# A change to a kernel

A Trainium2 kernel in raw Bass. Each change is traced through the code before it is run; then its result is given, and at the end why.

## The inputs

From the reference program:

~~~python
kernel_name = 'mk_pixart_resid_d1_seqx_r2_c351b1'
~~~

The reference program's inputs, by name, type and shape:

~~~text
x: float32 [8, 512, 512]
ctx_1024: float32 [8, 512, 512]
condB_pt: float32 [8]
_lenS2: int32 [8]
L0_xcond_W_a: float32 [512, 512]
L0_xcond_W_c: float32 [512, 1024]
L0_ffn_slot_init: float32 [64, 512]
L0_ffn_w1: float32 [1024, 256]
L0_ffn_b1: float32 [256]
L0_ffn_w2: float32 [256, 64]
L0_ffn_b2: float32 [64]
L0_ffn_tau: float32 [1]
L0_ffn_Wih: float32 [1536, 512]
L0_ffn_Whh: float32 [1536, 512]
L0_ffn_bih: float32 [1536]
L0_ffn_bhh: float32 [1536]
L0_ffn_wq: float32 [512, 128]
L0_ffn_bq: float32 [128]
L0_ffn_wk: float32 [512, 128]
L0_ffn_bk: float32 [128]
L0_ffn_wv: float32 [512, 512]
L0_ffn_bv: float32 [512]
L0_ffn_ln_g: float32 [512]
L0_ffn_ln_b: float32 [512]
L0_ffn_wvp: float32 [512, 512]
L0_ffn_bvp: float32 [512]
L0_ffn_wo: float32 [512, 512]
L0_ffn_bo: float32 [512]
~~~

## The kernel

This version passes the check below. Parts that the changes do not touch are left out, as marked.

~~~python
from contextlib import ExitStack
import concourse.bass as bass
from concourse import mybir
import numpy as np
F32, F32R, I32 = mybir.dt.float32, mybir.dt.float32r, mybir.dt.int32
ALU, ACT, AX = mybir.AluOpType, mybir.ActivationFunctionType, mybir.AxisListType
P = 128
NB, T, D = 8, 512, 512
KC = D // P
TPB = T // P
NT = NB * TPB
NPAIR = NB // 2
NS, TOPK = 64, 8
DQ, DH = D // 4, D // 2
HC = DH // P
GC = 3 * KC
REACH = 16.0
DEV = 128.0
WIN = 34
UNI, WS = WIN, WIN + 2
WG = 3
NG = -(-NB // WG)
WP = WG * WS
MASKED = 1.0e30
EPS = 1e-5
VECS = (("b1", HC), ("bih", GC), ("bhh", GC), ("bq", 1), ("bk", 1), ("ln_g", KC), ("ln_b", KC), ("bvp", KC))
SLOTS = NB * NS
HALF = D // 2
XW = HALF + 2
# ... lines 30 to 33 left out
TOPK_STEP = [TPB * b + 9 for b in range(NB - 1)] + [TPB * NB + 5]
SLOT_STEP = [TPB * b + 12 for b in range(NB)]
# ... lines 36 to 44 left out
def wait(eng, sem, value):
    if value > 0:
        eng.wait_ge(sem, value)
def live(t, lo=0, hi=NT):
    return lo <= t < hi
def program(nc, d):
# ... lines 51 to 56 left out
    def place(name, shape, dt, where):
        size = int(np.prod(shape[1:])) * 4
        at = cursor[where]
# ... lines 60 to 62 left out
    X = place("X", [P, NT, 2, XW], F32, "x")
# ... lines 64 to 71 left out
    GW_hi = place("GW_hi", [P, KC, WS + D], F32R, "a1")
    GW_lo = place("GW_lo", [P, KC, WS + D], F32R, "a1")
    EW3 = place("EW3", [WP, NB, D], F32R, "a1")
# ... lines 75 to 95 left out
    th = place("th", [P, D], F32, "a2")
# ... lines 97 to 101 left out
    hT_hi = place("hT_hi", [P, 2, KC, P], F32R, "a2")
    hT_lo = place("hT_lo", [P, 2, KC, P], F32R, "a2")
# ... lines 104 to 109 left out
    Wc2_raw = place("Wc2_raw", [P, KC, D], F32, "early")
    w1_raw = place("w1_raw", [P, KC, DH], F32, "early")
    w1b = place("w1b", [P, KC, DH], F32, "early")
# ... lines 113 to 122 left out
    at = place("at", [P, NPAIR, P], F32, "b2")
# ... lines 124 to 145 left out
    alT = place("alT", [P, NPAIR * TPB, P], F32, "keep")
    region("c4", cursor["keep"])
    SV = place("SV", [P, NPAIR, D], F32, "c4")
    siT = place("siT", [P, KC, SLOTS], F32, "keep")
# ... lines 150 to 153 left out
    ident = place("ident", [P, P], F32, "keep")
    ones = place("ones", [P, P], F32, "keep")
    first = place("first", [P, P], F32R, "keep")
    region("cm", cursor["keep"])
    cmean = place("cmean", [P, P], F32, "cm")
    A2 = place("A2", [P, 2, TPB, 2 * NS], F32, "keep")
    slotT = place("slotT", [P, KC, NS], F32, "keep")
    w2s = place("w2s", [P, HC, NS], F32, "keep")
    rows = place("rows", [P, D], F32, "keep")
    madd_r = place("madd_r", [P, NB * WS], F32R, "keep")
    bpr = rows[32:33, :]
    def small(name, cols, dt=F32, rows=P):
        return place(name, [rows, cols], dt, "keep")
    neghalf, half = small("neghalf", 4), small("halfmask", 2)
    st1, mr1 = small("st1", 6), place("mr1", [P, 4, 2], F32, "keep")
# ... lines 169 to 175 stand in the diff
    m8 = place("m8", [P, TPB, 8], F32, "keep")
    lgs, lsub, kept = (place(n, [P, TPB, NS], F32, "keep") for n in ("lgs", "lsub", "kept"))
    ksum, krec, kr = small("ksum", TPB), small("krec", TPB), small("kr", TPB)
    den, rden, sin = small("den", 1), small("rden", 1), small("sin", HALF)
    b2s = small("b2s", NS)
    hb, slotmean, itau, brz = small("hb", HC), small("slotmean", KC), small("itau", 1), small("brz", GC)
    wsum, wneg = small("wsum", KC), small("wneg", KC)
    nmax4, asum4, arec4 = (small(n, NPAIR) for n in ("nmax4", "asum4", "arec4"))
    stb, mrb, veb = (small(n, w) for n, w in (("stb", 6), ("mrb", 2), ("veb", 1)))
    vecs = small("vecs", sum(n for _, n in VECS))
    starts = np.cumsum([0] + [n for _, n in VECS]).tolist()
    b1, bih, bhh, bq, bk, lng, lnb, bvp = (vecs[:, a:a + n] for a, (_, n) in zip(starts, VECS))
# ... lines 188 to 207 left out
    EW_lo = place("EW_lo", [WP, NG, D], F32R, "ew")
    encf = place("encf", [P, TPB, P], F32, "ew")
    region("ew", cursor["ew"])
    ridx = place("ridx", [1, NB * WS], F32, "ew")
    assert cursor["ew"] <= persist_start + NPAIR * TPB * P * 4 + KC * SLOTS * 4
    region("c2", at_of("xhT"))
    OST = 8
    ost = place("ost", [P, OST, D], F32, "c2")
    region("c7", at_of("xT") + 2 * SLOTS * 4)
    stage = place("stage", [P, 2, TPB, P], F32, "c7")
# ... lines 218 to 231 stand in the diff
        return a.rearrange("p (h n) -> p h n", h=2)
    def dev_of(t):
        return X[:, t, 0, HALF + 1:HALF + 2]
    sems = {}
    def S(name):
        if name not in sems:
            sems[name] = ctx.enter_context(nc.semaphore("s_" + name))
        return sems[name]
    def bc(ap, n, axis):
        shape = list(ap.shape)
        return ap.unsqueeze(axis).broadcast_to(shape[:axis] + [n] + shape[axis:])
    def late(buf):
        return buf[:, 0, :].rearrange("p (c b s) -> p c b s", c=KC, s=NS)
    def mm3(pe, out, w_hi, w_lo, m_hi, m_lo, start, stop):
        pe.matmul(out, w_hi, m_hi, start=start, stop=False)
        pe.matmul(out, w_lo, m_hi, start=False, stop=False)
        return pe.matmul(out, w_hi, m_lo, start=False, stop=stop)
# ... lines 249 to 251 left out
    def chunks(name, lo=0, n=KC):
# ... lines 253 to 255 left out
    def _(sp):
        def x_load(t):
            sp.dma_start(tile_x(t), x_v[:, t, :, :]).then_inc(S(f"x_in{t % 4}"), 16)
        def xT_load(t):
            sp.dma_start(xT[:, t % 4, :, :], xT_v[:, :, t * P:(t + 1) * P]).then_inc(S(f"xT_in{t % 4}"), 16)
        for dst, src in ((win[:, :], d["win"]), (winrow[:, :], d["winrow"]), (leni[:, :], d["len"])):
            sp.dma_start(dst, src).then_inc(S("in_win"), 16)
# ... lines 263 to 266 left out
        sp.dma_start(Wc1T[:, :, :], chunks("WcT")).then_inc(S("in_wc1"), 16)
        sp.dma_start(Wc2_raw[:, :, :], chunks("WcT", KC)).then_inc(S("in_wc2"), 16)
# ... lines 269 to 271 left out
        sp.dma_start(w1_raw[:, :, :], chunks("w1")).then_inc(S("in_w1"), 16)
        sp.dma_start(w1b[:, :, :], chunks("w1", KC)).then_inc(S("in_w1"), 16)
        sp.dma_start(WvpT[:, :, :], chunks("WvpT")).then_inc(S("in_wo"), 16)
        sp.dma_start(Wo[:, :, :], chunks("wo")).then_inc(S("in_wo"), 16)
        sp.dma_start(WhhT[:, :, :], chunks("WhhT")).then_inc(S("in_whh"), 16)
        sp.wait_ge(S("flag"), 1)
        f = sp.value_load(flag[0:1, 0:1], min_val=0, max_val=NB)
        with sp.If(f > 0):
            with sp.Fori(0, NB * KC) as i:
                sp.wait_ge(S("u_read"), i + 1)
                b, c = i // KC, i % KC
                src = d["enc"].rearrange("(b l p) (c n) -> p b c l n", p=P, l=TPB, c=KC)
                sp.dma_start(encf[:, :, :], src[:, bass.ds(b, 1), bass.ds(c, 1), :, :]).then_inc(S("u_in"), 16)
        sp.wait_ge(S("ew"), 2 * NG)
        for bb in range(WG):
            for k, part in enumerate((EW_hi, EW_hi, EW_lo)):
                n = min(NG, -(-(NB - bb) // WG))
                sp.dma_start(EW3[k * WS:(k + 1) * WS, bb:bb + WG * (n - 1) + 1:WG, :].bitcast(F32),
                             part[bb * WS:(bb + 1) * WS, 0:n, :].bitcast(F32)).then_inc(S(f"ew3_{bb}"), 16)
        for t in range(4, NT):
            if t == 4:
                sp.wait_ge(S("g_mm"), KC)
            if t == 7:
                sp.wait_ge(S("ew_mm"), NG)
            if t == 11:
# ... lines 297 to 302 stand in the diff
        sp.wait_ge(S("cx"), NT)
        for c in range(KC):
            part = slice(3 * c * P, 3 * (c + 1) * P)
            sp.dma_start(WihT[:, :, part], chunks("WihT")[:, :, part]).then_inc(S(f"in_wih{c}"), 16)
        sp.dma_start(Wq[:, :, :], chunks("wq")).then_inc(S("in_qk"), 16)
        sp.dma_start(Wk[:, :, :], chunks("wk")).then_inc(S("in_qk"), 16)
        sp.dma_start(Wv[:, :, :], chunks("wv")).then_inc(S("in_v"), 16)
        sp.dma_start(bvr[:, :], d["bv"].broadcast_to([P, D])).then_inc(S("in_v"), 16)
        sp.dma_start(blockmask[:, :], d["blockmask"]).then_inc(S("in_v"), 16)
        for t in range(NT):
            sp.wait_ge(S("o"), t + 1)
            sp.dma_start(o_v[:, t, :], ost[:, t % OST, :]).then_inc(S(f"out{t % OST}"), 16)
        for i in range(OST):
            sp.wait_ge(S(f"out{i}"), 16 * (NT // OST))
    @block.gpsimd
    def _(pool):
        done = [0]
        def link(ins):
            done[0] += 1
            ins.then_inc(S("scale"), 1)
            pool.wait_ge(S("scale"), done[0])
        pool.memset(ident[:, :], 0.0).then_inc(S("zero"), 1)
        pool.memset(first[:, :].bitcast(F32), 0.0).then_inc(S("zero"), 1)
# ... lines 326 to 328 left out
        pool.memset(madd_r[:, :].bitcast(F32), 0.0).then_inc(S("const"), 1)
        pool.memset(cmean[:, :], -1.0 / D).then_inc(S("const"), 1)
# ... lines 331 to 339 left out
        for g in range(NG):
            pool.indirect_dma_start(encw[:, g, :], None, d["enc"],
                                    bass.IndirectOffsetOnAxis(ap=rowi[0:WP, g:g + 1], axis=0)).then_inc(S("encw"), 16)
        def keys(b):
            at = slice(b * WS, (b + 1) * WS)
            pool.tensor_copy(GW_hi[:, :, 0:WS], G_hi[:, :, at]).then_inc(S("keys"), 1)
            pool.tensor_copy(GW_lo[:, :, 0:WS], G_lo[:, :, at]).then_inc(S("keys"), 1)
        def scales1(t, n=2):
            pool.wait_ge(S("ag1"), t + n)
            c = slice(t % 4, t % 4 + n)
            wait(pool, S("sd1"), t // 2)
            link(pool.tensor_scalar(ve1[:, 0:n], mr1[:, c, 1], EPS, None, ALU.add))
            link(pool.tensor_tensor(rr1[:, c], ve1[:, 0:n], neghalf[:, 0:n], ALU.pow))
            pool.tensor_tensor(sd1[:, c], ve1[:, 0:n], rr1[:, c], ALU.mult).then_inc(S("sd1"), 1)
        def low_x(t):
            pool.wait_ge(S("hh"), t + 1)
            pool.tensor_tensor(hT_lo[:, t % 2, :, :], xT[:, t % 4, :, :], hT_hi[:, t % 2, :, :].bitcast(F32),
                               ALU.subtract).then_inc(S("hl"), 1)
        def residual(r):
            pool.wait_ge(S("th"), r + 1)
            pool.tensor_tensor(tile_x(r), tile_x(r), halves(th[:, :]), ALU.add).then_inc(S("x2"), 1)
        def scales2(r):
            pool.wait_ge(S("ag2"), r + 1)
            wait(pool, S("ms2"), r)
            link(pool.tensor_scalar(ve2[:, :], mr2[:, 1:2], EPS, None, ALU.add))
            pool.tensor_tensor(r2all[:, r:r + 1], ve2[:, :], neghalf[:, 0:1], ALU.pow).then_inc(S("rs2"), 1)
            pool.wait_ge(S("rs2"), r + 1)
            wait(pool, S("xn"), r)
            pool.tensor_scalar(nm2[:, :], mr2[:, 0:1], r2all[:, r:r + 1], -1.0, ALU.mult, ALU.mult).then_inc(S("nm2"), 1)
            link(pool.tensor_tensor(mr2[:, 1:2], ve2[:, :], r2all[:, r:r + 1], ALU.mult))
            pool.tensor_copy(X[:, r, :, HALF:XW], bc(mr2[:, :], 2, 1)).then_inc(S("ms2"), 1)
        def step(s):
# ... lines 372 to 379 stand in the diff
                scales1(s + 2)
            if s % TPB == TPB - 1 and live(s // TPB + 1, 0, NB):
# ... lines 382 to 387 stand in the diff
        for s in range(NT + 1):
            step(s)
        for c in range(KC):
            pool.wait_ge(S("gn"), c + 1)
            wait(pool, S("snt"), c - 1)
            pool.tensor_tensor(gd[:, c % 2, 0:EN].rearrange("p (b s) -> p b s", s=NS), bc(slotT[:, c, :], EB, 1),
                               gn[:, c % 2, 0:EN].rearrange("p (b s) -> p b s", s=NS), ALU.subtract).then_inc(S("gd"), 1)
        pool.wait_ge(S("gn"), 2 * KC)
        pool.wait_ge(S("snt"), KC)
        for b in range(NB - EB):
            pool.tensor_tensor(late(gd)[:, :, b, :], slotT[:, :, :], late(gn)[:, :, b, :], ALU.subtract).then_inc(S("gd"), 1)
# ... lines 399 to 402 left out
        for g in range(NPAIR):
            for par in range(2):
                pool.wait_ge(S("al_hi"), 2 * g + par + 1)
                pool.tensor_tensor(al_lo[:, par, :, :], stage[:, par, :, :], al_hi[:, par, :, :].bitcast(F32),
                                   ALU.subtract).then_inc(S("al_lo"), 1)
    @block.vector
    def _(v):
        count = {}
        def link(ins, name):
            count[name] = count.get(name, 0) + 1
            ins.then_inc(S(name), 1)
            v.wait_ge(S(name), count[name])
        def stats1(t):
            v.wait_ge(S(f"x_in{t % 4}"), 16 * (t // 4 + 1))
            wait(v, S("ag1"), t)
            link(v.bn_stats(st1[:, :], tile_x(t)), "stat")
            wait(v, S("sd1"), (t - 4) // 2 + 1)
            v.bn_aggr(mr1[:, t % 4, :], st1[:, :]).then_inc(S("ag1"), 1)
# ... lines 421 to 455 left out
        for c in range(KC):
            v.wait_ge(S("encT"), c + 1)
            v.tensor_copy(encWT[:, c, :], banks[c][:, 0:NG * WP]).then_inc(S("encWT"), 1)
        v.wait_ge(S("encWT"), KC)
        v.wait_ge(S("gall"), 1)
        with v.If(f > 0):
            v.sem_inc(S("u_out"), 1)
            with v.Fori(0, NB * KC) as i:
                v.wait_ge(S("u_mm"), i + 1)
                v.tensor_copy(encWT[:, bass.ds(i % KC, 1), bass.ds((i // KC) * WS + UNI, 1)],
                              bc(banks[7][:, 0:1], 1, 1)).then_inc(S("u_out"), 1)
# ... lines 467 to 474 left out
        link(v.tensor_scalar(b2s[:, :], b2s[:, :], itau[:, :], None, ALU.mult), "rt")
        link(v.tensor_reduce(slotmean[:, :], slotT[:, :, :], AX.X, ALU.add), "rt")
        v.tensor_scalar(slotmean[:, :], slotmean[:, :], 1.0 / NS, None, ALU.mult).then_inc(S("slotmean"), 1)
        link(v.tensor_tensor(brz[:, 0:2 * KC], bih[:, 0:2 * KC], bhh[:, 0:2 * KC], ALU.add), "rt")
        link(v.tensor_copy(brz[:, 2 * KC:], bhh[:, 2 * KC:]), "rt")
        stats1(1)
        stats1(2)
        for c in range(KC):
            v.wait_ge(S("g_mm"), c + 1)
            src = banks[4 + c][:, 0:NB * WS]
# ... lines 485 to 491 stand in the diff
        link(v.tensor_scalar(gw[0:WP, :], gw[0:WP, :], geo[:, 1:2], None, ALU.max), "rt")
        for g in range(NG):
            v.wait_ge(S("ew_mm"), g + 1)
            link(v.tensor_scalar(EW_hi[:, g, :], banks[4 + g][0:WP, :], gw[0:WP, g:g + 1], None, ALU.mult), "ew")
# ... lines 496 to 502 stand in the diff
        g3 = lambda a: a.rearrange("p (j s) -> p j s", s=NS)
        b3 = lambda a: a.rearrange("p (b s) -> p b s", s=NS)
        def early_slots(s):
            if s in RZ_AT:
                c = RZ_AT.index(s)
                w = c % 2
                wait(v, S("snt"), c - 1)
                for gate, (dst, name) in enumerate(((gr, "gr_in"), (gz, "gz_in"))):
                    v.wait_ge(S("gi"), 3 * c + gate + 1)
                    v.tensor_tensor(b3(dst[:, w, 0:EN]), b3(RING[gate][:, 0:EN]),
                                    bc(ghT[:, gate * KC + c, :], EB, 1), ALU.add).then_inc(S(name), 1)
            if s in N_AT:
# ... lines 515 to 520 left out
                v.tensor_tensor(gn[:, w, 0:EN], RING[2][:, 0:EN], gn[:, w, 0:EN], ALU.add).then_inc(S("gn_in"), 1)
            if s in NEW_AT:
# ... lines 523 to 527 left out
                v.scalar_tensor_tensor(SnT[:, c, 0:EN], gz[:, w, 0:EN], 0.5, gn[:, w, 0:EN], ALU.mult, ALU.add).then_inc(S("snt"), 1)
        def extras(s):
            if s == BIAS_STEP + 1:
                v.wait_ge(S("bp_mm"), 1)
                v.tensor_tensor(bpr, H1[32:33, :], bpr, ALU.add).then_inc(S("bp"), 1)
            if s == GATES_STEP + GATES_A:
                v.wait_ge(S("gh_mm"), GATES_A)
                v.tensor_tensor(ghT[:, 0:8, :], g3(SI[:, :]), bc(brz[:, 0:8], NS, 2), ALU.add).then_inc(S("gh"), 1)
            if s == GATES_STEP + GATES_A + 1:
                v.wait_ge(S("gh_mm"), GATES_A + 1)
                link(v.tensor_tensor(ghT[:, 8:12, :], g3(SI[:, 0:256]), bc(brz[:, 8:12], NS, 2), ALU.add), "rt")
                v.tensor_scalar(ghT[:, 8:12, :], ghT[:, 8:12, :], 0.5, None, ALU.mult).then_inc(S("gh"), 1)
        def low_xh(r):
            v.wait_ge(S("xhh"), r + 1)
            dst = slice(r % TPB * P, r % TPB * P + P)
            v.tensor_tensor(xhT_lo[:, :, dst], trX[:, :].rearrange("p (c n) -> p c n", c=KC),
# ... lines 544 to 552 stand in the diff
            wait(v, S("ms2"), r)
            v.bn_aggr(mr2[:, :], st2[:, :]).then_inc(S("ag2"), 1)
# ... lines 555 to 568 stand in the diff
                for q in range(TPB):
                    v.max(m8[:, q, :], lgs[:, q, :]).then_inc(S("m8"), 1)
            if part == 1:
                v.wait_ge(S("m8"), TPB * (b + 1))
                v.tensor_tensor(lsub[:, :, :], lgs[:, :, :], bc(m8[:, :, 0], NS, 2), ALU.subtract).then_inc(S("ls"), 1)
                for q in range(TPB):
                    v.match_replace(kept[:, q, :], m8[:, q, :], lgs[:, q, :], -3.0e38).then_inc(S("mr"), 1)
            if part == 2:
# ... lines 577 to 584 left out
                wait(v, S("si"), TPB * (b - 2))
                if b // 2 >= 2:
                    v.wait_ge(S("tt"), b // 2 - 1)
                v.tensor_tensor(A2[:, b // 2 % 2, :, par * NS:(par + 1) * NS], kept[:, :, :], bc(kr[:, :], NS, 2),
                                ALU.mult).then_inc(S("a2"), 1)
        def slot_inputs(b):
            v.wait_ge(S("si"), TPB * (b + 1))
            link(v.tensor_scalar(den[:, :], SI[:, HALF + 1:XW], 1e-8, None, ALU.add), "top")
            link(v.reciprocal(rden[:, :], den[:, :]), "top")
            wait(v, S("st"), b)
# ... lines 595 to 613 stand in the diff
                    if TOPK_STEP[b] + part == s:
# ... lines 615 to 620 stand in the diff
        for gate, (dst, name) in enumerate(((gr, "gr_in"), (gz, "gz_in"))):
            v.wait_ge(S("gi_late"), gate + 1)
            v.wait_ge(S("snt"), KC)
            for b in range(NB - EB):
                v.tensor_tensor(late(dst)[:, :, b, :], l4(LATE[gate])[:, :, b, :], ghT[:, gate * KC:(gate + 1) * KC, :],
                                ALU.add).then_inc(S(name), 1)
        v.wait_ge(S("gr"), KC + 1)
        for b in range(NB - EB):
            link(v.scalar_tensor_tensor(late(gn)[:, :, b, :], late(gr)[:, :, b, :], 1.0, ghT[:, 2 * KC:3 * KC, :],
                                        ALU.add, ALU.mult), "zl")
        v.wait_ge(S("gi_late"), 3)
        v.tensor_tensor(gn[:, 0, :], LATE[2], gn[:, 0, :], ALU.add).then_inc(S("gn_in"), 1)
        v.wait_ge(S("in_v"), 48)
        def scores(lo, hi, n):
# ... lines 635 to 637 left out
            v.tensor_reduce(nmax4[:, lo:hi], sc[:, lo:hi, :], AX.X, ALU.max, negate=True).then_inc(S("smx"), 1)
        def weights(lo, hi, n):
            v.wait_ge(S("sex"), hi)
            link(v.reciprocal(arec4[:, lo:hi], asum4[:, lo:hi]), "soft")
            v.tensor_tensor(at[:, lo:hi, :], at[:, lo:hi, :], bc(arec4[:, lo:hi], P, 2), ALU.mult).then_inc(S("satt"), 1)
        def weights_turned(lo, hi, n):
            v.wait_ge(S("satT"), n)
            v.tensor_copy(atT[:, lo:hi, :], s3(banks[4])[:, lo:hi, :]).then_inc(S("atT"), 1)
        def values(g):
            v.wait_ge(S("v"), g + 1)
            v.tensor_tensor(V[:, g, :], VB[g % 2], bvr[:, :], ALU.add).then_inc(S("vs"), 1)
# ... lines 649 to 708 left out
    def _(act):
        done = [0]
        def link(ins):
            done[0] += 1
            ins.then_inc(S("act_prep"), 1)
            act.wait_ge(S("act_prep"), done[0])
# ... lines 715 to 719 left out
        act.activation(gw[0:WP, :], wcl[0:WP, :], ACT.Exp, scale=-1.0 / DEV).then_inc(S("gw"), 1)
# ... lines 721 to 726 left out
        for c in range(KC):
            act.activation(WaT[:, c, :], WaT[:, c, :], ACT.Identity, bias=wneg[:, c:c + 1]).then_inc(S("wa"), 1)
        def high_x(t):
            act.wait_ge(S(f"xT_in{t % 4}"), 16 * (t // 4 + 1))
            wait(act, S("gwd"), t - 1)
            act.copy(hT_hi[:, t % 2, :, :], xT[:, t % 4, :, :]).then_inc(S("hh"), 1)
        def early_slots(s):
            if s in RZ_AT:
                c = RZ_AT.index(s)
                for buf, name in ((gr, "gr"), (gz, "gz")):
                    act.wait_ge(S(name + "_in"), c + 1)
                    act.activation(buf[:, c % 2, 0:EN], buf[:, c % 2, 0:EN], ACT.Tanh, scale=0.5).then_inc(S(name), 1)
            if s in N_AT:
                c = N_AT.index(s)
                act.wait_ge(S("gn_in"), c + 1)
                act.activation(gn[:, c % 2, 0:EN], gn[:, c % 2, 0:EN], ACT.Tanh,
                               bias=bih[:, 2 * KC + c:2 * KC + c + 1]).then_inc(S("gn"), 1)
        def high_xh(r):
            act.wait_ge(S("t2"), r + 1)
            b, h = r // TPB, r % TPB // 2
            wait(act, S("w1"), 4 * (b - 1) + 2 * h + 2 if b else 0)
            dst = slice(r % TPB * P, r % TPB * P + P)
            act.copy(xhT_hi[:, :, dst], trX[:, :].rearrange("p (c n) -> p c n", c=KC)).then_inc(S("xhh"), 1)
# ... lines 750 to 761 stand in the diff
            act.activation(halves(xh[:, :]), tile_x(r), ACT.Identity, bias=nm2[:, :], scale=r2all[:, r:r + 1]).then_inc(S("xn"), 1)
# ... lines 763 to 769 stand in the diff
                wait(act, S("lg"), b)
                for o in range(HC):
# ... lines 772 to 799 stand in the diff
                act.copy(Wp[:, s, :], HB[s % 2]).then_inc(S("wp"), 1)
# ... lines 801 to 806 stand in the diff
            for i, (dst, bias) in enumerate(((qT, bq), (kT, bk))):
                act.wait_ge(S("qk"), n + i + 1)
                act.activation(dst[:, lo:hi], banks[i][:, lo:hi], ACT.Identity, bias=bias[:, :]).then_inc(S("qkT"), 1)
        def exps(lo, hi, n):
            act.wait_ge(S("smx"), n)
            for g in range(lo, hi):
                act.activation(at[:, g, :], sc[:, g, :], ACT.Exp, bias=nmax4[:, g:g + 1],
                               accum_out=asum4[:, g:g + 1]).then_inc(S("sex"), 1)
        for buf, name in ((gr, "gr"), (gz, "gz")):
            act.wait_ge(S(name + "_in"), KC + NB - EB)
            act.activation(buf[:, 0, :], buf[:, 0, :], ACT.Tanh, scale=0.5).then_inc(S(name), 1)
        act.wait_ge(S("gn_in"), KC + 1)
        for c in range(KC):
            act.activation(gn[:, 0, c * LN:(c + 1) * LN], gn[:, 0, c * LN:(c + 1) * LN], ACT.Tanh,
                           bias=bih[:, 2 * KC + c:2 * KC + c + 1]).then_inc(S("gn"), 1)
        query_key(0, EN, 0)
        act.wait_ge(S("bp_all"), 1)
        act.copy(bpb[:, :], VB[1]).then_inc(S("bpb"), 1)
        act.wait_ge(S("snt"), KC + 1)
        act.copy(Wp_hi[:, :, :], Wp[:, :, :]).then_inc(S("yhi"), 1)
# ... lines 827 to 829 left out
        def turned_y(g):
            act.wait_ge(S("ytr"), g + 1)
            wait(act, S("sv_mm"), g - 1)
            for c in range(KC):
                act.activation(ynT[:, g % 2, c, :], banks[g % 2][:, c * P:(c + 1) * P], ACT.Identity,
                               bias=lnb[:, c:c + 1], scale=lng[:, c:c + 1]).then_inc(S("ynT"), 1)
# ... lines 836 to 840 left out
        def alpha_tiles(g, par):
            b = 2 * g + par
            wait(act, S("oc"), TPB * (b - 1))
            act.activation(stage[:, par, :, :], alT[:, TPB * g:TPB * (g + 1), :], ACT.Copy,
                           scale=half[:, par:par + 1]).then_inc(S("stage"), 1)
# ... lines 846 to 865 left out
    def _(pe):
        pe.wait_ge(S("flag"), 1)
        f = pe.value_load(flag[0:1, 0:1], min_val=0, max_val=NB)
        pe.wait_ge(S("ident"), 1)
# ... lines 870 to 889 left out
        pe.wait_ge(S("wa"), KC)
        for c in range(KC):
            for k in range(KC):
                last = pe.matmul(banks[4 + c][:, 0:NB * WS], WaT[:, k, c * P:(c + 1) * P], encWT[:, k, 0:NB * WS],
                                 start=k == 0, stop=k == KC - 1)
# ... lines 895 to 901 stand in the diff
            pe.wait_ge(S("g_lo"), g + 1)
            for k in range(KC):
                last = pe.matmul(banks[4 + g][0:WP, :], encWT[:, k, g * WP:(g + 1) * WP], Wc1T[:, k, :],
                                 start=k == 0, stop=k == KC - 1)
            last.then_inc(S("ew_mm"), 1)
        pe.wait_ge(S("in_w1"), 32)
# ... lines 908 to 914 stand in the diff
            if s < KC:
                if s == 0 and not late:
                    pe.wait_ge(S("in_wo"), 32)
                    pe.wait_ge(S("ew"), 2 * NG)
                wait(pe, S("wp"), s - 1)
                half_k = KC // 2
                for k in range(half_k * late, half_k * (late + 1)):
                    last = pe.matmul(HB[s % 2], WvpT[:, k, s * P:(s + 1) * P], Wo[:, k, :], start=k == 0, stop=k == KC - 1)
                if late:
                    last.then_inc(S("wp_mm"), 1)
            if s == BIAS_STEP and late:
                pe.wait_ge(S("wp"), KC)
                for k in range(KC):
                    last = pe.matmul(H1[32:33, :], bvp[:, k:k + 1], Wo[:, k, :], start=k == 0, stop=k == KC - 1)
                last.then_inc(S("bp_mm"), 1)
            if GATES_STEP <= s <= GATES_STEP + GATES_A and late:
                i = s - GATES_STEP
                if i == 0:
                    pe.wait_ge(S("in_whh"), 16)
                n = 2 * KC // GATES_A if i < GATES_A else KC
                if i == GATES_A:
                    pe.wait_ge(S("gh"), 1)
                for g in range(n):
                    j = (i * n if i < GATES_A else 2 * KC) + g
                    at = j * NS % BANK
                    for k in range(KC):
                        last = pe.matmul(SI[:, at:at + NS], WhhT[:, k, j * P:(j + 1) * P], slotT[:, k, :],
                                         start=k == 0, stop=k == KC - 1)
                last.then_inc(S("gh_mm"), 1)
        def early_gates(s):
            for i in range(GC):
                if EARLY_AT[i] == s:
                    c, gate = i // 3, i % 3
                    pe.wait_ge(S(f"in_wih{c}"), 16)
                    if i == 0:
                        pe.wait_ge(S("siv"), EB)
                        pe.wait_ge(S("th"), NT)
                        pe.wait_ge(S("xl"), NT)
# ... lines 953 to 958 left out
        def first_layer(s, part):
            for b in range(NB):
                if s in W1_STEP[b]:
                    n = W1_STEP[b].index(s)
                    h, o = n // HC, n % HC
                    if not part:
                        pe.wait_ge(S("w1s"), 2)
                        pe.wait_ge(S("xl"), TPB * b + 2 * h + 2)
                        if b == 0:
                            pe.wait_ge(S("wp"), KC)
                            pe.wait_ge(S("hb"), 1)
# ... lines 970 to 975 stand in the diff
                                   c == 0, c == KC - 1)
                    if part:
                        last.then_inc(S("w1"), 1)
        def logits(b):
            pe.wait_ge(S("ge"), 4 * (b + 1))
            wait(pe, S("lgs"), b)
            for q in range(TPB):
                for o in range(HC):
                    last = pe.matmul(LG[:, q * NS:(q + 1) * NS], h1T[:, o, q * P:(q + 1) * P], w2s[:, o, :],
                                     start=o == 0, stop=o == HC - 1)
            last.then_inc(S("lg"), 1)
        def slot_sums(b, q):
            if q == 0:
                pe.wait_ge(S("a2"), b + 1)
                pe.wait_ge(S("gh"), 2)
                wait(pe, S("sin"), b)
            pe.wait_ge(S("ms2"), TPB * b + q + 1)
            al = A2[:, b // 2 % 2, q, b % 2 * NS:(b % 2 + 1) * NS]
            for h in range(2):
                last = pe.matmul(SI[h * NS:(h + 1) * NS, 0:XW], al, X[:, TPB * b + q, h, :], start=q == 0, stop=q == TPB - 1)
# ... lines 996 to 1063 stand in the diff
        pe.wait_ge(S("split"), 3)
        pe.wait_ge(S("mask"), 1)
        for s in range(STEPS):
            step(s)
        def query_key(lo, hi):
            for n, W in enumerate((Wq, Wk)):
                for k in range(KC):
                    last = pe.matmul(banks[n][:, lo:hi], W[:, k, :], SnT[:, k, lo:hi], start=k == 0, stop=k == KC - 1)
# ... lines 1072 to 1099 left out
        def y_turned(g):
# ... lines 1101 to 1103 left out
            for c in range(KC):
                last = pe.transpose(banks[g % 2][:, c * P:(c + 1) * P], yn[:, g % 2, c * P:(c + 1) * P], ident[:, :])
            last.then_inc(S("ytr"), 1)
        def values_of(g):
            pe.wait_ge(S("ylo"), g + 2)
            if g > 1:
                pe.wait_ge(S("sv"), g - 1)
            for c in range(KC):
                last = mm3(pe, VB[g % 2], ynT_hi[:, g % 2, c, :], ynT_lo[:, g % 2, c, :], Wp_hi[:, c, :], Wp_lo[:, c, :],
                           c == 0, c == KC - 1)
            last.then_inc(S("sv_mm"), 1)
        pe.wait_ge(S("te"), NPAIR)
        pe.wait_ge(S("bp"), 1)
        pe.matmul(VB[1], ones[32:33, :], bpr, start=True, stop=True).then_inc(S("bp_all"), 1)
        pe.wait_ge(S("siv"), NB)
        for gate in range(3):
            for c in range(KC):
                for k in range(KC):
                    last = pe.matmul(LATE[gate][:, c * LN:(c + 1) * LN], WihT[:, k, (3 * c + gate) * P:(3 * c + gate + 1) * P],
                                     siT[:, k, EN:], start=k == 0, stop=k == KC - 1)
            last.then_inc(S("gi_late"), 1)
        pe.wait_ge(S("snt"), KC)
        pe.wait_ge(S("in_qk"), 32)
        query_key(0, EN)
# ... lines 1128 to 1212 left out
~~~

## The check

Each version is built for the chip and then run in the instruction-level simulator with its race detector on. The run must end, and the outputs must be finite and agree with the reference within bounds. A version can fail by a data race, a semaphore race, a deadlock, NaN or inf, wrong values, a read of memory that it has not written, or a refusal by the build. The simulator fills memory that was never written with NaN and refuses most reads of bytes that still belong to an earlier tile.

## Change 1, to the kernel above

~~~diff
--- before.py
+++ after.py
@@ -169,7 +169,7 @@
     ve1, rr1, sd1 = small("ve1", 2), small("rr1", 4), small("sd1", 4)
     st2, mr2, ve2, nm2 = small("st2", 6), small("mr2", 2), small("ve2", 1), small("nm2", 1)
     r2all = small("r2all", NT)
-    negmax, nmr, e, ev, esum, erec = (small("negmax", 1), small("nmr", 1), small("e", WS), small("ev", WS),
+    negmax, nmr, e, ev, esum, erec = (small("negmax", 1), small("nmr", 1), small("e", WS), small("ev", 1),
                                       small("esum", 1), small("erec", 1))
     stack = small("stack", WP)
     aTs = small("aTs", P, F32R)
@@ -218,14 +218,16 @@
     BANK = 512
     psum = ctx.enter_context(nc.psum_tensor("psum", [P, 8 * BANK], F32))
     banks = [psum[:, i * BANK:(i + 1) * BANK] for i in range(8)]
-    trS, trX, OA, OB, H0, H1, LG, SI = banks
+    H0, H1, trX, SI = banks[4:]
     HB = (H0, H1)
-    CB = (OA, H0, H1, SI)
-    RING = (OA, OB, trX)
-    LATE, YB, VB = (H0, H1, SI), (H1, SI), (OB, LG)
+    LG = H1[:, 0:TPB * NS]
+    CB = (banks[2], H0, H1, SI)
+    RING = (banks[2], banks[3], banks[1])
+    LATE, YB, VB = (H0, H1, SI), (H1, SI), (banks[3], banks[6])
     SC = BANK - HALF - WS
-    OUT = psum[:, 3 * BANK - HALF:3 * BANK + HALF]
-    ATC = TPB * NS
+    OA, OB = (banks[0], banks[2]), (banks[1], banks[3])
+    OUT = [psum[:, (2 * w + 1) * BANK - HALF:(2 * w + 1) * BANK + HALF] for w in range(2)]
+    AT = [OB[w][0:WP, HALF:HALF + P] for w in range(2)]
     def tile_x(t):
         return X[:, t, :, 0:HALF]
     def halves(a):
@@ -297,6 +299,7 @@
                 sp.wait_ge(S("wp"), KC)
             if t == 19:
                 sp.wait_ge(S("gh_mm"), GATES_A + 1)
+            sp.wait_ge(S("ag1"), t - 3)
             x_load(t)
             sp.wait_ge(S("hl"), t - 3)
             xT_load(t)
@@ -372,8 +375,8 @@
             r = s - 1
             if live(r):
                 residual(r)
-            if live(s + 1):
-                low_x(s + 1)
+            if live(s + 2):
+                low_x(s + 2)
             if live(r):
                 scales2(r)
             if s % 2 == 0 and live(s + 2):
@@ -382,6 +385,7 @@
                 pool.wait_ge(S("sc"), s + 1)
                 keys(s // TPB + 1)
         low_x(0)
+        low_x(1)
         scales1(0)
         pool.wait_ge(S("g_lo"), KC)
         keys(0)
@@ -485,7 +489,7 @@
             link(v.tensor_copy(G_hi[:, c, :], src), "g")
             v.tensor_tensor(G_lo[:, c, :], src, G_hi[:, c, :].bitcast(F32), ALU.subtract).then_inc(S("g_lo"), 1)
         v.wait_ge(S("wm_mm"), 1)
-        link(v.tensor_tensor(Wc2_raw[:, :, :], Wc2_raw[:, :, :], bc(trS[:, :], KC, 1), ALU.add), "split")
+        link(v.tensor_tensor(Wc2_raw[:, :, :], Wc2_raw[:, :, :], bc(banks[0], KC, 1), ALU.add), "split")
         link(v.tensor_copy(GW_hi[:, :, WS:], Wc2_raw[:, :, :]), "split")
         link(v.tensor_tensor(GW_lo[:, :, WS:], Wc2_raw[:, :, :], GW_hi[:, :, WS:].bitcast(F32), ALU.subtract), "split")
         v.wait_ge(S("gw"), 1)
@@ -496,7 +500,7 @@
             link(v.scalar_tensor_tensor(EW_lo[:, g, :], banks[4 + g][0:WP, :], gw[0:WP, g:g + 1],
                                         EW_hi[:, g, :].bitcast(F32), ALU.mult, ALU.subtract), "ew")
         v.wait_ge(S("hb_mm"), 1)
-        v.tensor_tensor(hb[:, :], trX[:, 0:HC], b1, ALU.add).then_inc(S("hb"), 1)
+        v.tensor_tensor(hb[:, :], banks[3][:, 0:HC], b1, ALU.add).then_inc(S("hb"), 1)
         v.wait_ge(S("in_w1"), 32)
         link(v.tensor_copy(w1_hi[:, :, :], w1_raw[:, :, :]), "w1s")
         link(v.tensor_tensor(w1_lo[:, :, :], w1_raw[:, :, :], w1_hi[:, :, :].bitcast(F32), ALU.subtract), "w1s")
@@ -544,9 +548,9 @@
                             xhT_hi[:, :, dst].bitcast(F32), ALU.subtract).then_inc(S("xl"), 1)
         def scores_max(s):
             v.wait_ge(S("sc"), s + 1)
-            link(v.tensor_reduce(negmax[:, :], OA[:, SC:SC + WS], AX.X, ALU.max, negate=True), "soft")
+            link(v.tensor_reduce(negmax[:, :], OA[s % 2][:, SC:SC + WS], AX.X, ALU.max, negate=True), "soft")
             v.wait_ge(S("sd1"), s // 2 + 1)
-            v.tensor_tensor(nmr[:, :], negmax[:, :], rr1[:, s % 4:s % 4 + 1], ALU.mult).then_inc(S("nmr"), 1)
+            v.tensor_scalar(nmr[:, :], negmax[:, :], rr1[:, s % 4:s % 4 + 1], None, ALU.mult).then_inc(S("nmr"), 1)
         def stats2(r):
             v.wait_ge(S("x2"), r + 1)
             link(v.bn_stats(st2[:, :], tile_x(r)), "stat")
@@ -555,14 +559,14 @@
         def weights_of(s):
             v.wait_ge(S("ex"), s + 1)
             link(v.reciprocal(erec[:, :], esum[:, :]), "soft")
-            link(v.tensor_scalar(ev[:, :], e[:, :], erec[:, :], sd1[:, s % 4:s % 4 + 1], ALU.mult, ALU.mult), "soft")
+            link(v.tensor_scalar(ev[:, :], erec[:, :], sd1[:, s % 4:s % 4 + 1], None, ALU.mult), "soft")
             wait(v, S("at"), s)
             st = stack[:, :].rearrange("p (a n) -> p a n", a=3)
-            link(v.tensor_copy(st[:, 0:3:2, :].bitcast(F32R), bc(ev[:, :], 2, 1)), "soft")
-            v.tensor_tensor(st[:, 1, :], ev[:, :], st[:, 0, :], ALU.subtract).then_inc(S("al"), 1)
+            link(v.tensor_scalar(st[:, 0:3:2, :].bitcast(F32R), bc(e[:, :], 2, 1), ev[:, :], None, ALU.mult), "soft")
+            v.scalar_tensor_tensor(st[:, 1, :], e[:, :], ev[:, :], st[:, 0, :], ALU.mult, ALU.subtract).then_inc(S("al"), 1)
         def logits_out(b):
             v.wait_ge(S("lg"), b + 1)
-            v.tensor_tensor(lgs[:, :, :], g3(LG[:, 0:TPB * NS]), bc(b2s[:, :], TPB, 1), ALU.add).then_inc(S("lgs"), 1)
+            v.tensor_tensor(lgs[:, :, :], g3(LG), bc(b2s[:, :], TPB, 1), ALU.add).then_inc(S("lgs"), 1)
         def topk(b, part):
             if part == 0:
                 v.wait_ge(S("lgs"), b + 1)
@@ -595,19 +599,16 @@
             v.tensor_scalar(sin[:, :], SI[:, 0:HALF], SI[:, HALF:HALF + 1], rden[:, :],
                             ALU.subtract, ALU.mult).then_inc(S("sin"), 1)
         def step(s):
-            extras(s)
-            if live(s + 3):
-                stats1(s + 3)
-            if live(s - 2):
-                low_xh(s - 2)
+            if live(s - 3):
+                low_xh(s - 3)
             if s in TOPK_STEP:
                 logits_out(TOPK_STEP.index(s))
             if live(s):
                 scores_max(s)
-            if live(s - 1):
-                stats2(s - 1)
-            if live(s):
                 weights_of(s)
+            if live(s + 3):
+                stats1(s + 3)
+            extras(s)
             early_slots(s)
             for b in range(NB):
                 for part in range(3):
@@ -615,6 +616,8 @@
                         topk(b, part)
                 if SLOT_STEP[b] + TPB - 1 == s:
                     slot_inputs(b)
+            if live(s - 1):
+                stats2(s - 1)
         for s in range(STEPS):
             step(s)
         l4 = lambda a: a.rearrange("p (c b s) -> p c b s", c=KC, s=NS)
@@ -750,12 +753,12 @@
         def exp_of(s):
             act.wait_ge(S("nmr"), s + 1)
             wait(act, S("al"), s)
-            act.activation(e[:, :], OA[:, SC:SC + WS], ACT.Exp, bias=nmr[:, :], scale=rr1[:, s % 4:s % 4 + 1],
+            act.activation(e[:, :], OA[s % 2][:, SC:SC + WS], ACT.Exp, bias=nmr[:, :], scale=rr1[:, s % 4:s % 4 + 1],
                            accum_out=esum[:, :]).then_inc(S("ex"), 1)
         def turned_weights(s):
             act.wait_ge(S("at"), s + 1)
             wait(act, S("cx"), s)
-            act.copy(aTs[0:WP, :], LG[0:WP, ATC:ATC + P]).then_inc(S("as"), 1)
+            act.copy(aTs[0:WP, :], AT[s % 2]).then_inc(S("as"), 1)
         def norm2(r):
             act.wait_ge(S("nm2"), r + 1)
             wait(act, S("t2"), r)
@@ -763,7 +766,7 @@
         def tanh_of(s):
             act.wait_ge(S("cx"), s + 1)
             wait(act, S("x2"), s)
-            act.activation(th[:, :], OUT[:, :], ACT.Tanh, scale=rr1[:, s % 4:s % 4 + 1]).then_inc(S("th"), 1)
+            act.activation(th[:, :], OUT[s % 2], ACT.Tanh, scale=rr1[:, s % 4:s % 4 + 1]).then_inc(S("th"), 1)
         def gelu(b):
             for h in range(2):
                 act.wait_ge(S("w1"), 4 * b + 2 * h + 2)
@@ -772,28 +775,29 @@
                     act.activation(h1T[:, o, h * HT:(h + 1) * HT], HB[h][:, o * HT:(o + 1) * HT], ACT.Gelu,
                                    bias=hb[:, o:o + 1]).then_inc(S("ge"), 1)
         def step(s):
-            if live(s - 2):
-                high_xh(s - 2)
-            if live(s + 1):
-                high_x(s + 1)
+            if live(s - 3):
+                high_xh(s - 3)
+            if live(s - 1):
+                turned_weights(s - 1)
             if live(s):
                 exp_of(s)
+            if live(s - 2):
+                norm2(s - 2)
+            if live(s - 1):
+                tanh_of(s - 1)
+            if live(s + 2):
+                high_x(s + 2)
             for b in range(NB):
+                if SLOT_STEP[b] + TPB == s:
+                    act.wait_ge(S("st"), b + 1)
+                    act.copy(siT[:, :, b * NS:(b + 1) * NS].rearrange("p (h k) s -> p k h s", h=2),
+                             trX[:, 0:HALF].rearrange("p (k h s) -> p k h s", k=2, h=2)).then_inc(S("siv"), 1)
+                if b % 2 and SLOT_STEP[b] + 1 == s:
+                    act.wait_ge(S("tt"), b // 2 + 1)
+                    act.copy(alT[:, b // 2 * TPB:(b // 2 + 1) * TPB, :], trX.rearrange("p (q n) -> p q n", q=TPB)).then_inc(S("te"), 1)
                 if TOPK_STEP[b] + 1 == s:
                     act.wait_ge(S("ls"), b + 1)
                     act.activation(lsub[:, :, :], lsub[:, :, :], ACT.Exp).then_inc(S("ek"), 1)
-                if SLOT_STEP[b] + TPB == s:
-                    act.wait_ge(S("st"), b + 1)
-                    act.copy(siT[:, :, b * NS:(b + 1) * NS].rearrange("p (h k) s -> p k h s", h=2),
-                             trS[:, 0:HALF].rearrange("p (k h s) -> p k h s", k=2, h=2)).then_inc(S("siv"), 1)
-                if b % 2 and SLOT_STEP[b] + 1 == s:
-                    act.wait_ge(S("tt"), b // 2 + 1)
-                    act.copy(alT[:, b // 2 * TPB:(b // 2 + 1) * TPB, :], trS.rearrange("p (q n) -> p q n", q=TPB)).then_inc(S("te"), 1)
-            if live(s):
-                turned_weights(s)
-                tanh_of(s)
-            if live(s - 1):
-                norm2(s - 1)
             early_slots(s)
             if live(s, 0, KC):
                 act.wait_ge(S("wp_mm"), s + 1)
@@ -801,6 +805,7 @@
             if s in GELU_STEP:
                 gelu(GELU_STEP.index(s))
         high_x(0)
+        high_x(1)
         for s in range(STEPS):
             step(s)
         def query_key(lo, hi, n):
@@ -895,7 +900,7 @@
             last.then_inc(S("g_mm"), 1)
         pe.wait_ge(S("in_wc2"), 16)
         for k in range(KC):
-            last = pe.matmul(trS[:, :], cmean[:, :], Wc2_raw[:, k, :], start=k == 0, stop=k == KC - 1)
+            last = pe.matmul(banks[0], cmean[:, :], Wc2_raw[:, k, :], start=k == 0, stop=k == KC - 1)
         last.then_inc(S("wm_mm"), 1)
         pe.wait_ge(S("in_wc1"), 16)
         for g in range(NG):
@@ -908,7 +913,7 @@
         pe.wait_ge(S("slotmean"), 1)
         for o in range(HC):
             for k in range(KC):
-                last = pe.matmul(trX[:, o:o + 1], w1b[:, k, o * P:(o + 1) * P], slotmean[:, k:k + 1],
+                last = pe.matmul(banks[3][:, o:o + 1], w1b[:, k, o * P:(o + 1) * P], slotmean[:, k:k + 1],
                                  start=k == 0, stop=k == KC - 1)
         last.then_inc(S("hb_mm"), 1)
         def extras(s, late):
@@ -970,6 +975,8 @@
                             if h:
                                 pe.wait_ge(S("bp"), 1)
                         wait(pe, S("ge"), 4 * (b - 1) + 2 * h + 2 if b else 0)
+                        if h:
+                            wait(pe, S("lgs"), b)
                     for c in range(2 * part, 2 * part + 2):
                         last = mm3(pe, HB[h][:, o * HT:(o + 1) * HT], w1_hi[:, c, o * P:(o + 1) * P], w1_lo[:, c, o * P:(o + 1) * P],
                                    xhT_hi[:, c, h * HT:(h + 1) * HT], xhT_lo[:, c, h * HT:(h + 1) * HT],
@@ -996,68 +1003,81 @@
             last.then_inc(S("si"), 1)
         def turn_alpha(b, q):
             if b % 2 and q == 1:
-                pe.wait_ge(S("siv"), b)
+                wait(pe, S("siv"), b)
                 for i in range(TPB):
-                    last = pe.transpose(trS[:, i * P:(i + 1) * P], A2[:, b // 2 % 2, i, :], ident[:, :])
+                    last = pe.transpose(trX[:, i * P:(i + 1) * P], A2[:, b // 2 % 2, i, :], ident[:, :])
                 last.then_inc(S("tt"), 1)
         def turn_slots(b):
             pe.wait_ge(S("sin"), b + 1)
-            wait(pe, S("siv"), b)
             wait(pe, S("te"), (b + 1) // 2)
             for k in range(2):
-                last = pe.transpose(trS[:, k * P:(k + 1) * P], sin[:, k * P:(k + 1) * P], ident[:, :])
+                last = pe.transpose(trX[:, k * P:(k + 1) * P], sin[:, k * P:(k + 1) * P], ident[:, :])
             last.then_inc(S("st"), 1)
         def score(s):
             hi, lo = hT_hi[:, s % 2, :, :], hT_lo[:, s % 2, :, :]
             pe.wait_ge(S("hl"), s + 1)
-            wait(pe, S("th"), s)
+            wait(pe, S("th"), s - 1)
             if s % TPB == 0:
                 pe.wait_ge(S("keys"), 2 * (s // TPB) + 2)
+            if s == 1:
+                pe.wait_ge(S("hb"), 1)
             for c in range(KC):
-                mm3(pe, OA[:, SC:], hi[:, c, :], lo[:, c, :], GW_hi[:, c, 0:WS + HALF], GW_lo[:, c, 0:WS + HALF],
+                mm3(pe, OA[s % 2][:, SC:], hi[:, c, :], lo[:, c, :], GW_hi[:, c, 0:WS + HALF], GW_lo[:, c, 0:WS + HALF],
                     c == 0, c == KC - 1)
             b = s // TPB
-            pe.matmul(OA[:, SC:SC + WS], first[:, :], madd_r[:, b * WS:(b + 1) * WS], start=False, stop=True,
+            pe.matmul(OA[s % 2][:, SC:SC + WS], first[:, :], madd_r[:, b * WS:(b + 1) * WS], start=False, stop=True,
                       skip_group_check=True).then_inc(S("sc"), 1)
+        def right_half(s):
+            hi, lo = hT_hi[:, s % 2, :, :], hT_lo[:, s % 2, :, :]
             for c in range(KC):
-                last = mm3(pe, OB[:, 0:HALF], hi[:, c, :], lo[:, c, :], GW_hi[:, c, WS + HALF:], GW_lo[:, c, WS + HALF:],
+                last = mm3(pe, OB[s % 2][:, 0:HALF], hi[:, c, :], lo[:, c, :], GW_hi[:, c, WS + HALF:], GW_lo[:, c, WS + HALF:],
                            c == 0, c == KC - 1)
             last.then_inc(S("gwd"), 1)
+        def turn_weights(s):
+            pe.wait_ge(S("al"), s + 1)
+            pe.transpose(AT[s % 2], stack[:, :], ident[:, :]).then_inc(S("at"), 1)
+        def context(s):
+            pe.wait_ge(S("as"), s + 1)
+            if s % TPB == 0 and s // TPB < WG:
+                pe.wait_ge(S(f"ew3_{s // TPB}"), 16 * 3)
+            for n, out in enumerate((OA[s % 2][:, BANK - HALF:], OB[s % 2][:, 0:HALF])):
+                last = pe.matmul(out, aTs[0:WP, :], EW3[0:WP, s // TPB, n * HALF:(n + 1) * HALF], start=False,
+                                 stop=True, skip_group_check=True)
+            last.then_inc(S("cx"), 1)
         def step(s):
             if live(s):
                 score(s)
+            if live(s - 1):
+                turn_weights(s - 1)
+            if live(s):
+                right_half(s)
+            if live(s - 1):
+                context(s - 1)
             for b in range(NB):
-                if SLOT_STEP[b] + TPB == s:
+                q = s - SLOT_STEP[b]
+                if live(q, 0, TPB):
+                    slot_sums(b, q)
+            turns = [b for b in range(NB) if s == SLOT_STEP[b] + TPB or (b % 2 and s == SLOT_STEP[b] + 1)]
+            if turns:
+                wait(pe, S("xl"), min(s - 2, NT))
+            for b in turns:
+                if s == SLOT_STEP[b] + TPB:
                     turn_slots(b)
-                if live(s - SLOT_STEP[b], 0, TPB):
-                    turn_alpha(b, s - SLOT_STEP[b])
+                else:
+                    turn_alpha(b, 1)
             extras(s, 0)
             first_layer(s, 0)
-            if live(s):
-                pe.wait_ge(S("al"), s + 1)
-                if s in TOPK_STEP:
-                    pe.wait_ge(S("lgs"), TOPK_STEP.index(s) + 1)
-                wait(pe, S("as"), s)
-                pe.transpose(LG[0:WP, ATC:ATC + P], stack[:, :], ident[:, :]).then_inc(S("at"), 1)
             first_layer(s, 1)
-            if live(s):
-                pe.wait_ge(S("as"), s + 1)
-                if s % TPB == 0 and s // TPB < WG:
-                    pe.wait_ge(S(f"ew3_{s // TPB}"), 16 * 3)
-                for n, out in enumerate((OA[:, BANK - HALF:], OB[:, 0:HALF])):
-                    last = pe.matmul(out, aTs[0:WP, :], EW3[0:WP, s // TPB, n * HALF:(n + 1) * HALF], start=False,
-                                     stop=True, skip_group_check=True)
-                last.then_inc(S("cx"), 1)
             for b in range(NB):
-                if live(s - SLOT_STEP[b], 0, TPB):
-                    slot_sums(b, s - SLOT_STEP[b])
                 if LOGIT_STEP[b] == s:
                     logits(b)
             extras(s, 1)
             early_gates(s)
-            if live(s - 1):
-                pe.wait_ge(S("xn"), s)
-                wait(pe, S("xl"), s - 1)
+            if live(s - 2):
+                pe.wait_ge(S("xn"), s - 1)
+                wait(pe, S("xl"), s - 2)
+                wait(pe, S("siv"), len([b for b in range(NB) if SLOT_STEP[b] + TPB <= s]))
+                wait(pe, S("te"), len([b for b in range(1, NB, 2) if SLOT_STEP[b] + 1 <= s]))
                 for c in range(KC):
                     last = pe.transpose(trX[:, c * P:(c + 1) * P], xh[:, c * P:(c + 1) * P], ident[:, :])
                 last.then_inc(S("t2"), 1)
~~~

### Trace

1. The hunks in order.
- `ev` shrinks from WS to 1 column.
- Bank names: trX is bank 6, `LG` is `H1[:, 0:256]`, OA is banks (0, 2), OB is banks (1, 3), and `AT[w]` is `OB[w][0:WP, 256:384]`.
- SP adds a wait on `ag1` before each x load of its loop over tiles 4 to 31.
- Pool runs `low_x` two tiles ahead.
- Vector: wm and hb reads are renamed, score parity is added, the weights arithmetic changes and the step is reordered.
- ACT: the step is reordered, and siT and alT are copied from trX.
- PE: first_layer gains an `lgs` wait. score, turn_weights, right_half and context are split across two steps, and the turns and trX waits change.

2. x loads. At t=4, `ag1 >= 1` means stats1(0) has finished. At t=7, `ag1 >= 4` needs stats1(3), in vector step 0. At t=31 it needs 28, given by stats1(27) in step 24. The x load of tile 4 would increment `x_in0`, and stats1(0) has already passed its wait on it. The first tiles load before this loop, so nothing circles back.

3. hT slots. Does `low_x(s + 2)` overwrite a tile in use? `high_x(t)` waits for `gwd >= t - 1`, so right_half(t-2) has finished with that slot. `low_x(t)` waits for `hh >= t + 1`, so it follows. Tile 2 waits for gwd 1, tile 17 for 16 and tile 31 for 30. The slots are safe.

4. rr1 and sd1 slots. Pool step s (even) writes slots (s+2)%4 and (s+3)%4, last used by tiles s-2 and s-1. It first runs residual(s-1), which waits for `th >= s`. tanh_of(s-1) follows cx, as, at and al of tile s-1, so every reader has finished. stats1(s+3) waits for sd1 of the pair that holds s-1.

5. New vector operands. `ev` is [P,1] fp32. It serves as a per-partition scalar for `tensor_scalar` on bc(e), shape [P,2,36], and for `scalar_tensor_tensor`. Both inputs are SBUF. `ev` is written and linked before either read. `e` is rewritten only after `wait(act, S("al"), s)`. The arithmetic e*(erec*sd1) matches the old product up to rounding.

6. Step waits for cycles, at s=10.
- PE score(10) needs th 9, from ACT step 9.
- turn_weights(9) needs al 10, from vector step 9.
- context(9) needs as 10, from ACT step 10, where turned_weights(9) precedes exp_of(10).
- Transposes of r=8 need xn 9, from norm2(8) in ACT step 10, after pool nm2 9 in pool step 9.
- xl 8 needs low_xh(7), vector step 10, fed by high_xh(7), ACT step 10, and t2 8 from PE step 9.
No cycle appears. The W1, LOGIT and EARLY step constants are left out, so their distances cannot be checked.

7. LG inside H1. Logits(b) wait for `ge >= 4(b+1)`, so both halves of H1 have been read. The h=1 half of block b+1 waits for `lgs >= b+1`. No H1 group is open when logits start, subject to the unseen steps.

8. Bank access by engine. For tile s, DVE and then ACT read OA[s%2]. PE writes OB[s%2] and, for tile s-1, the other pair. ACT reads AT[(s-1)%2] while right_half(s) writes the other OB bank. score(s+1) waits for `th >= s`. This closes the collisions in the rolling part.

9. Does the transpose into AT disturb an accumulation in the same bank? For tile 0, PE step 0 runs score(0) and right_half(0). The latter fills `OB[0][:, 0:HALF]`, bank 1 columns 0-255, with start at c=0. Step 1 runs turn_weights(0): `pe.transpose(AT[0], stack[:, :], ident[:, :])`, bank 1 columns 256-383, partitions 0-107. context(0) then runs a matmul into `OB[s % 2][:, 0:HALF]` with `start=False`, meant to add to right_half(0).

The Trainium skill on PSUM says that a first_mm instruction clears the written bits of the whole 2 KiB bank on every quadrant touched. The next matmul without first_mm then overwrites. WP is 3*36 = 108, which rounds up to all four quadrants.

10. Does this transpose carry first_mm? No start argument is printed. The loop transposes fp32 tiles into the same trX columns again and again, and the old code did so too. The Trainium skill says that an fp32 transpose sets its bits and that a write without first_mm adds where they are set. Each trX tile would then add onto the last one. The old results were right, so the transpose must begin its own group.

The bits of bank 1 columns 0-255 are therefore clear when context(0) arrives. It replaces the hidden-state product by the window term alone. Tile 1 does the same in bank 3, tile 16 in bank 1 and tile 31 in bank 3. OA holds no transpose, so the left half stays right. In the old code the transpose went to LG in bank 6, while OA and OB were banks 2 and 3, so no open sum was hit. The right 256 columns of every tile enter tanh wrong, stay finite and flow through the residual.

11. Bank 6 after the loop. turn_slots(7) runs at PE step 44 into trX, and ACT copies it and raises siv to 8. PE then waits for te 4 and bp 1 and writes `VB[1]`, also bank 6. `pe.wait_ge(S("siv"), NB)` stands only after that matmul. The te copy for block 7 is in ACT step 41, before the siv copy of step 44, so it does not order the two. Old trS was bank 0, which kept them apart. An unseen early_gates wait (omitted lines) on a tanh from ACT step 44 or later could order them. This race is possible but not settled by the printed lines.

12. Early and late banks. Bank 0 (wm) is read before PE passes split 3. hb is read from bank 3, and score(1) waits for hb before right_half(1). RING keeps banks 2, 3 and 1 behind `th >= NT`. These are ordered.

13. Weighing. The cleared bits of step 9 happen on every tile and every schedule, and give finite wrong numbers. The bank 6 overlap of step 11 depends on omitted lines. It would be reported as a race if nothing orders it. The forecast is wrong values, with a data race as the second candidate.

Verdict before the run: it gives wrong values (chance of passing: 9 in 100).

### Result

The version failed with a data race.

~~~text
PsumBankConflict: PSUM bank conflict (core 0): Activation READ(psum) and the earlier PE WRITE(psum) both use PSUM bank 6, partitions 0-31, and nothing orders them: the earlier instruction is PE instruction #1737 and engine Activation is only synchronized with PE instructions through #1736.
Prior Instruction I-5836 :  PE Matmult wait:S[s_bp]>=1 out=[dt.float32@psum_set+3072:[[4096, 128], [1, 512]]] in=[dt.float32@rows_116_set+16384:[[512, 1], [1, 512]], dt.float32@ones_110_set+4096:[[128, 1], [1, 128]]] start_tensor_calc=True stop_tensor_calc=True tile_size=(32, 128) tile_position=(32, 0)  update:S[s_bp_all]++1
Current Instruction I-3434 : ACT TensorCopy wait:S[s_st]>=8 out=[dt.float32@siT_105_set+448:[[2048, 128], [512, 2], [1024, 2], [1, 64]]] in=[dt.float32@psum_set+3072:[[4096, 128], [1, 256]]]  update:S[s_siv]++1
~~~

## Trying a fix

Step 11 found this fault: PE #1737 is the `VB[1]` matmul that raises `s_bp_all`, and the Activation read waiting for `s_st` 8 is block 7's siT copy from trX, also bank 6. The existing `siv >= NB` wait must precede that matmul.

~~~diff
--- before.py
+++ after.py
@@ -1135,6 +1135,6 @@
         pe.wait_ge(S("te"), NPAIR)
         pe.wait_ge(S("bp"), 1)
+        pe.wait_ge(S("siv"), NB)
         pe.matmul(VB[1], ones[32:33, :], bpr, start=True, stop=True).then_inc(S("bp_all"), 1)
-        pe.wait_ge(S("siv"), NB)
         for gate in range(3):
             for c in range(KC):
~~~

The eighth siv increment completes with the last ACT copy from bank 6, so the bias matmul then follows it. That copy needs only st 8, raised inside the PE loop, so moving the wait closes no cycle. The remaining risk is the one of steps 9 and 10: each transpose into AT may clear the written bits of the right half before `context` adds to it. The race would have hidden such wrong values, and this weighs heavily. Chance of passing: 45 in 100.

The patched version gave wrong values.

~~~text
output 0 (8, 512, 512): relative error 2.995e-01 (under 2e-2 is asked for); farthest at (3, 121, 346): -0.9044313430786133 for 0.949057936668396
~~~

### A second try, on top of the first

The first race is gone, and the fault of steps 9 and 10, which it hid, now shows: relative error 2.995e-01 where less than 2e-2 is asked for. `AT[s % 2]` lies in the bank of `OB[s % 2]`, and `turn_weights(s)` runs after `right_half(s)` and before `context(s)`, which adds with `start=False`. The transpose clears the bank's written bits, so the window term replaces the right half. A repair needs a place where no sum is open. The other OB bank is free once tanh of tile s-1 has read it, and `right_half(s+1)` opens its own group there afterwards. So AT moves to `OB[1 - w]`. `turn_weights(s)` waits for `th >= s`, which covers the last tile too, and `right_half(s)` waits for `as >= s`, so that ACT has left the bank.

~~~diff
--- before.py
+++ after.py
@@ -228,5 +228,5 @@
     OA, OB = (banks[0], banks[2]), (banks[1], banks[3])
     OUT = [psum[:, (2 * w + 1) * BANK - HALF:(2 * w + 1) * BANK + HALF] for w in range(2)]
-    AT = [OB[w][0:WP, HALF:HALF + P] for w in range(2)]
+    AT = [OB[1 - w][0:WP, HALF:HALF + P] for w in range(2)]
     def tile_x(t):
         return X[:, t, :, 0:HALF]
@@ -1030,4 +1030,5 @@
         def right_half(s):
             hi, lo = hT_hi[:, s % 2, :, :], hT_lo[:, s % 2, :, :]
+            wait(pe, S("as"), s)
             for c in range(KC):
                 last = mm3(pe, OB[s % 2][:, 0:HALF], hi[:, c, :], lo[:, c, :], GW_hi[:, c, WS + HALF:], GW_lo[:, c, WS + HALF:],
@@ -1036,4 +1037,5 @@
         def turn_weights(s):
             pe.wait_ge(S("al"), s + 1)
+            wait(pe, S("th"), s)
             pe.transpose(AT[s % 2], stack[:, :], ident[:, :]).then_inc(S("at"), 1)
         def context(s):
~~~

Each transpose now comes before the group that `right_half` starts in that bank, and the sum waiting for `context` lies in the other bank. At PE step s, `as >= s` needs `turned_weights(s - 1)`, whose `at` is raised just before and whose `cx` comes from PE step s-1. `high_x(s + 2)` comes later in ACT's step, so no cycle appears. The bank 3 read of hb is covered by `score(1)`. A further hidden fault, perhaps in left-out lines, is the main risk. Chance of passing: 80 in 100.

The patched version passed the check.

The pass bears out both faults. The moved `siv` wait ended the race in the first run; the three later hunks were tested only together, and nothing ran on a chip. The patch cures both, but `right_half(s)` no longer runs beside ACT's copy of the turned weights of tile s-1. "A repair needs a place where no sum is open" is too strong: by the rule in step 10, an fp32 transpose without first_mm would clear nothing.

## Why change 1 failed

Two rules decide the case, both from the Trainium skill's PSUM page. First, two engines may not use one bank and quadrant unordered. Before the change the siT copy read `trS`, bank 0, while `VB[1]` was bank 6, so a `siv` wait placed after the bias matmul was harmless. That page reports a hardware error and wrong reads, so a chip would be exposed too whenever the two overlap. The matmul could also overwrite the slot inputs before they are copied.

Second, first_mm clears the written bits of the whole bank on every quadrant touched, even of a sum whose last matmul has `stop=True`. A later write with `start=False` then overwrites. Before the change the turned weights went to `LG`, bank 6, away from the sums in banks 2 and 3.

In the patched version the transpose still clears a bank, but tanh has already read the sum there, and any group that `right_half` starts there comes afterwards (none does after the last tile).

The trace in hindsight. Step 11 found the exact pair, then left it open on the thought that an unprinted `early_gates` wait "could order them", and step 13 ranked it second. The printed order was reason to weigh it more: the waits printed just before the VB[1] matmul are on `te` and `bp` only, and step 11 itself had shown that `te` comes from ACT step 41, before the `siv` copy of step 44. Only the omitted waits could have ordered the pair, and the run shows that they did not. Step 13 also treated the check as if values were compared first. The race detector acts during the run, so a race comes before any comparison with the reference.

The second fault, found in steps 9 and 10, is real. With only the race mended, the first try's run gave finite wrong values, and the patched version, which moves the transpose to the other pair's bank, passes. The verdict named a true fault, but not the one that the check meets first.

To carry over. When PSUM banks are renamed, list for each reused bank the last access, read or write, by each engine and check that something orders it before the next access to the same quadrants by another engine. Check also that no write which clears a bank's bits on the same quadrants falls between a sum and a later addition to it. A race found this way is met before any wrong value is compared.
